# A change to a kernel

A Trainium2 kernel in Tile. Each change is traced through the code before it is run; then its result is given, and at the end why.

## The inputs

From the reference program:

~~~python
kernel_name = 'mk_conv_attn_hybrid_d2_conv_nhwc384_2615e8'
~~~

The reference program's inputs, by name, type and shape:

~~~text
x: float32 [4, 32, 32, 384]
L0_conv_w_q: float32 [384, 384]
L0_conv_b_q: float32 [384]
L0_conv_w_off0: float32 [3, 3, 64, 384]
L0_conv_b_off0: float32 [384]
L0_conv_ln_g: float32 [384]
L0_conv_ln_b: float32 [384]
L0_conv_w_offp: float32 [64, 2]
L0_conv_w_k: float32 [384, 384]
L0_conv_b_k: float32 [384]
L0_conv_w_v: float32 [384, 384]
L0_conv_b_v: float32 [384]
L0_conv_w_out: float32 [384, 384]
L0_conv_b_out: float32 [384]
L0_conv_rpe: float32 [63, 63, 6]
L1_attn_qkv_w: float32 [384, 1152]
L1_attn_qkv_b: float32 [1152]
L1_attn_proj_w: float32 [384, 384]
L1_attn_proj_b: float32 [384]
L1_attn_lambda_k1: float32 [12, 32]
L1_attn_lambda_v1: float32 [12, 32]
L1_attn_lambda_k2: float32 [12, 32]
L1_attn_lambda_v2: float32 [12, 32]
L1_ffn_gate_w: float32 [384, 4]
L1_ffn_gate_b: float32 [4]
L1_ffn_w1: float32 [4, 384, 1536]
L1_ffn_b1: float32 [4, 1536]
L1_ffn_w2: float32 [4, 1536, 384]
L1_ffn_b2: float32 [4, 384]
~~~

## The kernel

This version passes the check below. Parts that the changes do not touch are left out, as marked.

~~~python
import math
from contextlib import ExitStack
import numpy as np
import concourse.bass as bass
import concourse.tile as tile
from concourse import mybir
from concourse.masks import make_identity
from concourse._compat import with_exitstack
F32 = mybir.dt.float32
I32 = mybir.dt.int32
AF = mybir.ActivationFunctionType
ALU = mybir.AluOpType
AX = mybir.AxisListType
PSUM = bass.MemoryType.PSUM
DRAM = bass.MemoryType.DRAM
P = 128
B, HI, WI, NC = 4, 32, 32, 384
N = HI * WI
NB = N // P
CK = NC // P
G, GC = 6, 64
WP = WI + 2
NPIX = (HI + 1) * WP
# ... lines 24 to 76 left out
class Plan:
    LAG = 0.15
    def __init__(self, **bufs):
        self.bufs = bufs
        self.steps = []
    def step(self, name, engine, cost, rank, run, needs=(), takes=(), gives=(), lag=0.0, after=0.0, put=0.0):
        own = name[:-1] if isinstance(name, tuple) else name
        rank += SHIFT.get(group(name, engine), 0.0)
        takes, gives = ([t if isinstance(t, tuple) else (t, own) for t in g] for g in (takes, gives))
        self.steps.append((name, engine, cost, rank, run, list(needs), takes, gives, lag, after, put))
# ... lines 87 to 94 left out
    def emit(self, begin):
# ... lines 96 to 100 left out
        while any(left.values()):
# ... lines 102 to 111 left out
            name, e, cost, _, run, _, takes, gives, lag, _, put = best
# ... lines 113 to 115 left out
            for b, key in takes:
                held[b].append(key)
            for got in gives:
# ... lines 119 to 124 left out
def bc(ap, axis, n):
    dims = [list(d) for d in ap.ap]
    dims.insert(axis, [0, n])
    return bass.AP(ap.tensor, ap.offset, dims)
@with_exitstack
def body(
    ctx: ExitStack,
# ... lines 132 to 137 left out
):
    nc = tc.nc
    ctx.enter_context(nc.allow_non_contiguous_dma(reason="images and small vectors"))
    dram = ctx.enter_context(tc.tile_pool(name="dram", bufs=1, space=DRAM))
    const = ctx.enter_context(tc.tile_pool(name="const", bufs=1))
# ... lines 143 to 145 left out
    ident = const.tile([P, P], F32, tag="ident", name="ident")
    make_identity(nc, ident)
    ones = const.tile([P, P], F32, tag="ones", name="ones")
    nc.vector.memset(ones, 1.0)
    BK, BV, BQ, BO = CK, 2 * CK, 3 * CK, 4 * CK
    B1 = BO + G
    NROW = B1 + E_N * HC
    cols = const.tile([P, NROW], F32, tag="cols", name="cols")
# ... lines 154 to 159 stand in the diff
        for e in range(2):
            r0 = (2 * f + e) * 32
            nc.gpsimd.memset(pick[r0 : r0 + 1, f : f + 1], 1.0)
    token = ab.tile([P, 2], F32, tag="token", name="token")
    nc.gpsimd.memset(token, 0.0)
    widx = [ab.tile([P, NB, G], I32, tag=f"widx{b}", name=f"widx{b}") for b in range(B)]
    q_d = [dram.tile([CK, P, N], F32, tag=f"q_d{b}", name=f"q_d{b}") for b in range(B)]
    k_d = [dram.tile([CK, P, N], F32, tag=f"k_d{b}", name=f"k_d{b}") for b in range(B)]
    v_d = [dram.tile([N, NC], F32, tag=f"v_d{b}", name=f"v_d{b}") for b in range(B)]
    img = [dram.tile([G * NPIX, 2 * GC], F32, tag=f"img{b}", name=f"img{b}") for b in range(B)]
# ... lines 170 to 176 left out
    def row_bcast(dst, src):
        nc.scalar.dma_start(dst, bc(src, 0, P))
# ... lines 179 to 190 left out
    early_ctx = ExitStack()
    early = early_ctx.enter_context(tc.tile_pool(name="early", bufs=1))
# ... lines 193 to 197 left out
    shifts = [
        [ab.tile([P, CK], F32, tag=f"{n}{b}", name=f"{n}{b}") for n in ("gs", "gt")] for b in range(B)
    ]
    xss = {}
    def turn(pt, b, f, c):
        for j in range(4):
            nc.tensor.transpose(
                pt[:, j * P : (j + 1) * P], xss[b, f][:, j, c * P : (c + 1) * P], ident
# ... lines 206 to 221 left out
    def keys_copy(kt, ps, c):
        nc.scalar.activation(kt, ps, AF.Identity, scale=GC**-0.5, bias=cols[:, BK + c : BK + c + 1])
# ... lines 224 to 239 left out
    with tc.tile_pool(name="a_w", bufs=1) as aw, tc.tile_pool(name="a_1", bufs=1) as a1, tc.tile_pool(
        name="a_2", bufs=2
    ) as a2, tc.tile_pool(name="a_3", bufs=2) as a3, tc.tile_pool(name="a_s", bufs=2) as asm, tc.tile_pool(
        name="a_cv", bufs=1, space=PSUM
    ) as pcv, tc.tile_pool(name="a_mm", bufs=2, space=PSUM) as pmm, tc.tile_pool(
        name="a_tr", bufs=3, space=PSUM
    ) as ptr, tc.tile_pool(name="a_st", bufs=1, space=PSUM) as pst:
        by_hand = ExitStack()
        by_hand.enter_context(
# ... lines 249 to 255 left out
        K4 = NB // 2
        plan = Plan(tr=3, mm=2, cv=2, st=1, xin=3, xT=2, oT=2, o=2, pr=1, ga=4, xs00=1, xs01=1, xs10=1, xs11=1, xsT0=1, xsT1=1, kt=5, mv=3, off=3, w=3, pidx=5, w4=5, vt0=1, vt1=1, vt2=1, sh=1)
# ... lines 258 to 267 left out
        blank = a1.tile([P, K4, NC], F32, tag="pr", name="blank")
# ... lines 269 to 289 left out
        for hf in range(2):
            nc.scalar.dma_start(
                rows[BO : BO + G, hf * GC : (hf + 1) * GC], b_off0.rearrange("(g p) -> g p", p=GC)
            )
        wq = aw.tile([P, CK, NC], F32, tag="wq", name="wq")
        wc = aw.tile([P, 9, CK, GC], F32, tag="wc", name="wc")
        lng = aw.tile([P, NC], F32, tag="lng", name="lng")
        lnb = aw.tile([P, NC], F32, tag="lnb", name="lnb")
        wp = aw.tile([P, GC, 2], F32, tag="wp", name="wp")
# ... lines 299 to 309 left out
        for g in range(G):
            r0 = (g % 2) * GC
            step(
                ("wc", g), "SP", 1.5, 3,
                load(wc[r0 : r0 + GC, :, g // 2, :], w_taps[:, :, g * GC : (g + 1) * GC]),
# ... lines 315 to 317 left out
        def small_loads():
            for dst, src in (
                (lng, bc(ln_g, 0, P)), (lnb, bc(ln_b, 0, P)), (ref, c_ref), (base, c_base),
                (wp.rearrange("p c t -> p (c t)"), bc(w_offp.rearrange("c t -> (c t)"), 0, P)),
            ):
                nc.gpsimd.dma_start(dst, src)
        def small_parts():
            nc.vector.tensor_copy(refs, bc(ref[:, :, :], 2, G))
            for g in range(1, G // 2):
                nc.vector.tensor_copy(base[:, 1, 2 * g : 2 * g + 2], base[:, 1, 0:2])
            nc.vector.tensor_copy(starts, bc(base[:, 1, :], 1, NB))
# ... lines 329 to 331 left out
        step("small", "Pool", 14.0, 0, small_loads)
        step("parts", "DVE", 1.0, 5, small_parts, ["small"])
        def columns():
# ... lines 335 to 338 left out
            nc.vector.tensor_scalar(
                cols[:, BK : BK + CK], cols[:, BK : BK + CK], GC**-0.5, None, ALU.mult
# ... lines 341 to 443 left out
        for b in range(B):
            for f in range(2):
                step(
                    ("x", b, f), "SP", 3.3, (0, 2, 10, 14)[b], (lambda b=b, f=f: load_image(b, f)),
                    takes=[("xin", (b, f))], lag=1.6,
# ... lines 449 to 485 left out
        def group_norm(b):
# ... lines 487 to 533 left out
            edge = asm.tile([G, GC], F32, tag="edge", name=f"edge{b}")
# ... lines 535 to 537 left out
            for e in range(2):
                at = 0 if e == 0 else HI
                nc.sync.dma_start(iv[:, at, :, e, :], bc(edge[:, :], 1, WP))
                for side in (0, WP - 1):
                    nc.sync.dma_start(
                        iv[:, 1 - e : 1 - e + HI, side, e, :], bc(edge[:, :], 1, HI)
# ... lines 544 to 592 left out
        def convolved(b, f, c):
            at = places["cv"] = 1 - places.get("cv", 1)
            ps = [t[:, at, :] for t in pcv_s]
            for t in range(9):
                dy, dx = divmod(t, 3)
                for s in range(2):
                    half = slice(s * GC, (s + 1) * GC)
                    for h in range(2):
                        y0 = 16 * f + 8 * h + dy
                        nc.tensor.matmul(
                            ps[s][h * GC : (h + 1) * GC, :],
# ... lines 604 to 616 left out
            if (b, f) not in os_:
                os_[b, f] = a2.tile([P, K4, NC], F32, tag="o", name=f"o{b}_{f}")
            pt = ptr.tile([P, 2, 2, 2, GC], F32, tag="tr", name=f"pt_o{b}_{f}_{c}")
# ... lines 620 to 626 left out
            for s in range(2):
                nc.scalar.copy(
                    os_[b, f].rearrange("p (h j) c -> p j h c", h=2)[
                        :, :, :, c * P + s * GC : c * P + (s + 1) * GC
# ... lines 631 to 635 left out
        def offsets(b, k0, n):
            f, q0 = divmod(k0, K4)
            o = os_[b, f][:, q0 : q0 + n, :]
            blocks = slice(k0, k0 + n)
            def small(tag, *dims, dt=F32, bufs=3):
                t = asm.tile([P, K4, *dims], dt, tag=tag, bufs=bufs, name=f"{tag}{b}_{k0}")
                return t[:, :n]
            mv = small("omv", 2)
            for k in range(n):
                st = asm.tile([P, 6], F32, tag="bn", name=f"obn{b}_{k0 + k}")
                nc.vector.bn_stats(st, o[:, k, :])
                nc.vector.bn_aggr(mv[:, k, :], st)
            a = small("na")
            nc.vector.tensor_scalar(a, mv[:, :, 1], 0.001, None, ALU.add)
            yield
            r = small("nr")
            nc.scalar.activation(r, a, AF.Sqrt)
            yield
            newton(r, a, small("nt"))
            mr = small("omr")
# ... lines 656 to 662 left out
            nc.vector.tensor_tensor(o, o, bc(lng[:, :], 1, n), ALU.mult)
            yield
            nc.vector.tensor_tensor(o, o, bc(lnb[:, :], 1, n), ALU.add)
# ... lines 666 to 668 left out
            off = small("off", G, 2)
            for t_ in range(2):
                pr = a1.tile([P, K4, NC], F32, tag="pr", name=f"pr{b}_{t_}_{k0}")[:, :n]
                nc.vector.tensor_tensor(
                    pr.rearrange("p k (g c) -> p (k g) c", c=GC),
                    o.rearrange("p k (g c) -> p (k g) c", c=GC),
                    bc(wp[:, :, t_], 1, n * G),
# ... lines 676 to 678 left out
                nc.vector.tensor_reduce(
                    off[:, :, :, t_], pr.rearrange("p k (g c) -> p k g c", c=GC), AX.X, ALU.add
                )
                yield
            nc.scalar.activation(off, off, AF.Tanh)
            yield
            pos = small("pos", G, 2, bufs=9)
            nc.vector.scalar_tensor_tensor(pos, off, HI / 2.0, refs[:, blocks], ALU.mult, ALU.add)
            def floor(dst, src):
                i = small("fl_i", G, 2, dt=I32, bufs=1)
                nc.vector.tensor_copy(i, src)
                nc.vector.tensor_copy(dst, i)
                gt = small("fl_g", G, 2, bufs=1)
                nc.vector.tensor_tensor(gt, dst, src, ALU.is_gt)
                nc.vector.tensor_tensor(dst, dst, gt, ALU.subtract)
            w = small("w", G, 2)
            nc.vector.tensor_scalar(w, pos, 0.5, None, ALU.add)
            fl = small("fl", G, 2)
            floor(fl, w)
            nc.vector.tensor_scalar(fl, fl, 0.0, float(WP - 2), ALU.max, ALU.min)
            ad = small("ad", G, bufs=1)
# ... lines 700 to 706 stand in the diff
            nc.vector.tensor_tensor(w, w, fl, ALU.subtract)
# ... lines 708 to 714 stand in the diff
                        w4[:, :, :, s_, e], (w if s_ else w1_)[:, :, :, 0], (w if e else w1_)[:, :, :, 1],
                        ALU.mult,
                    )
            w4s.update({(b, k0 + k): w4[:, k] for k in range(n)})
            yield
            s = small("s", G, 2, bufs=1)
            nc.vector.tensor_scalar(s, pos, -1.0, 1.0, ALU.mult, ALU.add)
            nc.vector.tensor_scalar(s, s, float(-U_LO), float(F_N - 1 - U_LO), ALU.max, ALU.min)
            fs = small("fs", G, 2, bufs=1)
# ... lines 724 to 730 left out
            ad = small("ad2", G, bufs=1)
# ... lines 732 to 738 left out
        xss.update({
            (b, f): (spare, x0)[b % 2][:, 4 * f : 4 * f + 4, :] for b in range(B) for f in range(2)
        })
        def fetch(b, k):
            ga = a3.tile([P, G, 2, 2 * GC], F32, tag="ga", bufs=4, name=f"ga{b}_{k}")
            for g in range(G):
                nc.gpsimd.indirect_dma_start(
                    out=ga[:, g].rearrange("p s c -> p (s c)"),
                    out_offset=None,
                    in_=img[b][:, :],
                    in_offset=bass.IndirectOffsetOnAxis(
                        ap=pidxs[b, k][:, g : g + 1], axis=0
                    ),
                )
            gas[b, k] = ga
        def sampled(b, k):
            f, k4 = divmod(k, 4)
            ga = gas.pop((b, k))
            v = ga.rearrange("p g s (e c) -> p (g s e) c", c=GC)
            nc.vector.tensor_tensor(
                v, v, bc(w4s[b, k].rearrange("p g s e -> p (g s e)"), 2, GC), ALU.mult
            )
            d = a3.tile([P, G, 2 * GC], F32, tag="d", bufs=1, name=f"d{b}_{k}")
            nc.vector.tensor_tensor(d, ga[:, :, 0, :], ga[:, :, 1, :], ALU.add)
            nc.vector.tensor_tensor(
                xss[b, f][:, k4, :].rearrange("p (g c) -> p g c", c=GC),
                d[:, :, :GC], d[:, :, GC:], ALU.add,
# ... lines 766 to 790 left out
        for b in range(B):
            q_at, c_at, x_at = QUERIES[b], CONV[b], KEYS[b]
            before = QUERIES[b - 1] if b else 0
            for f in range(2):
                for c in every:
                    plan.chain(
                        ("T", b, f, c), channels(b, f, c),
                        [("PE", 0.65, before + 6.0 + f), ("ACT", 0.65, 3), ("DVE", 0.72, 3)],
                        {
                            0: {
                                "takes": ["tr"] + ([("xT", (b, f))] if c == 0 else []),
                                "gives": [("xin", (b, f))] if c == CK - 1 else [], "needs": [("x", b, f)] + ([("T", b, f, 0, 0)] if c else []),
                            },
                            1: {"gives": ["tr"]},
                        },
                    )
            plan.chain(
# ... lines 808 to 814 left out
                {
                    0: {"needs": [("T", b, f, c, 2) for f in range(2) for c in every] + [("grp", 1)]},
                    15: {"lag": 2.5}, 16: {"lag": 3.0},
                    **{i: {"takes": [("st", (b, i))]} for i in (1, 3, 5, 9, 13)},
                    **{i + 1: {"gives": [("st", (b, i))]} for i in (1, 3, 5, 9, 13)},
                },
            )
            for c in every if b == 0 else ():
                plan.chain(
                    ("H", c), next_row(c), [("PE", 0.5, -9), ("ACT", 0.3, 1)],
                    {
                        0: {"takes": ["mm"], "needs": [("S", 0, 12), "wq"]},
                        1: {"gives": ["mm"], "needs": [("cols", 1)]},
                    },
                )
            for f in range(2):
                for c in every:
                    plan.chain(
                        ("Q", b, f, c), queries(b, f, c),
                        [("PE", 2.8, q_at + f if b or f else -10), ("ACT", 1.4, 2), ("SP", 1.2, 5)],
                        {
                            0: {
                                "takes": ["mm"], "gives": [("xT", (b, f))] if c == CK - 1 else [],
                                "needs": [("S", b, 11 + f), "wq"] + ([("H", 2, 0)] if b == 0 and f else []),
                            },
                            1: {
                                "takes": ["kt"], "gives": ["mm"],
# ... lines 842 to 844 left out
                            2: {"gives": ["kt"], "lag": 2.5},
                        },
                    )
            for f in range(2):
                for c in every:
                    plan.chain(
# ... lines 851 to 855 left out
                        {
                            0: {
                                "takes": ["cv"],
# ... lines 859 to 861 left out
                            1: {"takes": ["oT"], "gives": ["cv"]},
                            2: {"takes": ["tr"] + ([("o", (b, f))] if c == 0 else []), "gives": ["oT"],
                                "needs": [("C", b, f, 0, 2)] if c else [],
                            },
                            3: {"gives": ["tr"]},
                        },
                    )
                sizes = (K4 // 2, K4 // 2) if b == f == 0 else (K4,)
                for i, n in enumerate(sizes):
                    k0, r = K4 * f + i * n, n / K4
                    o_done, at = i == len(sizes) - 1, 3 + b + 2 * i - (2 if b == f == 0 else 0)
                    plan.chain(
                        ("N", b, k0), offsets(b, k0, n),
# ... lines 875 to 881 left out
                        {
                            0: {
                                "needs": [("C", b, f, c, 3) for c in every] + ["parts"],
                                "takes": [("mv", (b, k0))],
                            },
                            2: {"gives": [("mv", (b, k0))]},
                            7: {"takes": [("pr", (b, k0, 0)), ("off", (b, k0))]},
                            8: {"gives": [("pr", (b, k0, 0))]},
                            9: {
                                "takes": [("pr", (b, k0, 1))], "gives": [("o", (b, f))] if o_done else [],
# ... lines 892 to 902 stand in the diff
                        ("G", b, k), "Pool", 8.6, 1 + b + 0.01 * k, (lambda b=b, k=k: fetch(b, k)),
                        [("N", b, k0, 12), ("S", b, 16)] + [("rec", b, i) for i in range(2 * G)]
                        + [("G", b - 1, i) for i in range(NB) if b]
                        + [("G", b, i) for i in range(k0) if b == B - 2],
                        takes=[("ga", (b, k))], gives=[("pidx", (b, k0))] if done else [],
                    )
                    step(("L", b, k), "queue", 0.0, 0, lambda: None, [("G", b, k)], lag=2.6)
                    step(
                        ("M", b, k), "DVE", 3.4, 2.2 + b, (lambda b=b, k=k: sampled(b, k)),
                        [("L", b, k), ("N", b, k0, 13)] + ([("M", b, k - 1)] if k % K4 else []),
                        takes=[(f"xs{b % 2}{f}", (b, f))] if k % K4 == 0 else [],
                        gives=[("ga", (b, k))] + ([("w4", (b, k0))] if done else []),
# ... lines 915 to 917 left out
                for c in every:
                    plan.chain(
                        ("X", b, f, c), turned(b, f, c),
                        [("PE", 0.65, x_at + 10 * f - 1), ("ACT", 0.85, 2)],
                        {
                            0: {
                                "takes": ["tr"] + ([(f"xsT{f}", (b, f))] if c == 0 else []),
                                "gives": [(f"xs{b % 2}{f}", (b, f))] if c == CK - 1 else [],
# ... lines 926 to 928 left out
                            1: {"gives": ["tr"]},
# ... lines 930 to 933 left out
                for c in every:
                    plan.chain(
                        ("K", b, f, c), keys(b, f, c),
                        [("PE", 2.8, x_at + 10 * f + (0.5, 1.5, 3.5)[c]), ("ACT", 0.75, 2), ("SP", 1.2, 5)],
                        {
                            0: {"takes": ["mm"], "needs": [("X", b, f, i, 1) for i in every] + ["wk"]},
                            1: {"takes": ["kt"], "gives": ["mm"]}, 2: {"gives": ["kt"], "lag": 2.5},
                        },
                    )
                for k4 in range(4):
                    plan.chain(
                        ("V", b, f, k4), values_(b, f, k4),
                        [("PE", 2.1, x_at + 10 * f + (4.5, 5.5, 7, 8)[k4]), ("ACT", 0.55, 2), ("SP", 0.9, 5)],
                        {
                            0: {
                                "takes": ["mm"], "gives": [(f"xsT{f}", (b, f))] if k4 == 3 else [],
                                "needs": [("X", b, f, i, 1) for i in every] + ["wv"],
                            },
                            1: {"takes": [(f"vt{k4 % 3}", (b, f, k4))], "gives": ["mm"]},
                            2: {"gives": [(f"vt{k4 % 3}", (b, f, k4))], "lag": 2.5},
# ... lines 954 to 956 left out
        by_hand.close()
    def layer_norm(pool, small, x, b, name, tag="ln"):
        mv = small.tile([P, NB, 2], F32, tag="mv", name=f"{name}mv{b}")
        for k in range(NB):
            st = small.tile([P, 6], F32, tag="bn", name=f"{name}bn{b}_{k}")
            nc.vector.bn_stats(st, x[:, k, :])
            nc.vector.bn_aggr(mv[:, k, :], st)
        r = rstd_of(small, mv[:, :, 1], 1e-5, [P, NB], f"{name}r{b}")
# ... lines 965 to 969 left out
            yield k, t
    def load_early():
        nc.sync.dma_start(x0, x1_d[0].rearrange("(k p) c -> p k c", p=P))
        nc.sync.dma_start(qkvw, qkv_w.rearrange("(a p) d -> p a d", p=P))
        nc.sync.dma_start(bkv, bc(qkv_b[NC : 3 * NC], 0, P))
    with tc.tile_pool(name="b_w", bufs=1) as bwp, tc.tile_pool(name="b_qkv", bufs=2) as bq, tc.tile_pool(
        name="b_win", bufs=4
# ... lines 977 to 984 stand in the diff
        bo = bwp.tile([P, NC], F32, tag="bo", name="bo")
        units = [(b, h) for b in range(B) for h in range(G)]
        ao = {}
        heads = {}
        HALF = [slice(e * GC, (e + 1) * GC) for e in range(2)]
        FULL = [slice(f * 512, (f + 1) * 512) for f in range(2)]
        SYNC = mybir.DependencyInfo(mybir.DependencyClass.Sync, mybir.DependencyReason.DATA)
        KP = NB // 2
        NP = KP * len(units)
        def load_qk(u):
            b, h = u
            c, r0 = h // 2, (h % 2) * GC
            q = bq.tile([P, N], F32, tag="q", name=f"q{b}_{h}")
            k = bq.tile([P, NB, GC], F32, tag="k", name=f"k{b}_{h}")
            ks = k_d[b][c][r0 : r0 + GC, :].rearrange("p (a e j) -> p a e j", e=2, j=GC)
            for e in range(2):
                nc.sync.dma_start(q[HALF[e], :], q_d[b][c][r0 : r0 + GC, :])
                nc.sync.dma_start(k[HALF[e]], ks[:, :, 1 - e, :])
            return q, k
        def load_v(i):
            b, h = units[i]
            v = bq.tile([P, NB, GC], F32, tag="v", name=f"v{b}_{h}")
            nc.sync.dma_start(
                v, v_d[b][:, h * GC : (h + 1) * GC].rearrange("(k p) c -> p k c", p=P)
# ... lines 1009 to 1012 left out
        def rows_of(p, e):
            return slice(free_rows(2 * (p % KP) + e), HI)
        wholes = {}
        state = {}
        def fetch_windows(p):
            if p < NP:
                b, h = units[p // KP]
                for e in range(2):
                    nb = 2 * (p % KP) + e
                    win = bwin.tile([P, WROWS * WIN], F32, tag="win", name=f"win{b}_{h}_{nb}")
                    nc.gpsimd.indirect_dma_start(
                        out=win[:, : (WROWS - free_rows(nb)) * WIN],
                        out_offset=None,
                        in_=tables[h // 2][:, :],
# ... lines 1027 to 1032 stand in the diff
        def upper(p, e):
            if p < NP:
                whole = bt.tile([P, HI, WIN], F32, tag="t", name=f"t{p}_{e}")
                z = rows_of(p, e).start
                if z:
                    nc.gpsimd.memset(whole[:, :z, :], 0.0)
                t, wholes[p, e] = whole[:, rows_of(p, e), :], whole
                n = t.shape[1] * WIN
# ... lines 1041 to 1045 left out
        def lower(p, e):
            if p < NP:
                tf = ts[p, e].rearrange("p y x -> p (y x)")
                state["gate"] = nc.vector.scalar_tensor_tensor(
# ... lines 1050 to 1056 left out
        def lower_beside(p, e):
            if p < NP:
# ... lines 1059 to 1062 left out
                tc.add_manual_dep(i_.ins, state["gate"].ins.name, SYNC, reason="beside the readings of PSUM")
        def left(p, e):
            if p < NP:
                o = bo_.tile([P, GC], F32, tag="o", bufs=4, name=f"o{p}_{e}")
                nc.scalar.activation(o, twice, AF.Copy, scale=weight(p, e, 2))
                os_[p, e] = o
        def scores(p, step):
            if p >= NP:
                return
            i, kp = divmod(p, KP)
            if step == 0:
                if kp == 0 and i:
                    qk[i] = load_qk(units[i])
                pss[p] = bps.tile([P, 2, N], F32, tag="s", name=f"ps{p}")
# ... lines 1077 to 1080 left out
            for f in range(2):
                at = slice(FULL[f].start + (free_rows(2 * kp + d) * WI if f == 0 else 0), FULL[f].stop)
                z = free_rows(2 * kp + e) * WI if f == 0 else 0
                for q_at in ([slice(0, z), slice(z, 512)] if z and step else [FULL[f]]):
                    for r in range(2):
                        made.append(nc.tensor.matmul(
                            ps[HALF[1 - r], e, q_at], k[HALF[r], 2 * kp + e, :], q[HALF[r], q_at],
# ... lines 1088 to 1122 left out
        def running(p):
            if p < NP:
                i, kp = divmod(p, KP)
                if kp == 1:
                    ms[i] = bm.tile([P, 2, N], F32, tag="m", bufs=1, name=f"m{i}")
                if kp:
                    nc.vector.tensor_tensor(ms[i], Ss[p - 1] if kp == 1 else ms[i], Ss[p], ALU.max)
                if kp == KP - 1:
                    nc.vector.tensor_tensor(ms[i][:, 0, :], ms[i][:, 0, :], ms[i][:, 1, :], ALU.max)
        def highest(i, part):
            if i >= len(units):
                return
            if part == 0:
                pm = bps.tile([P, NB, P], F32, tag="x", name=f"pm{i}")
# ... lines 1137 to 1144 left out
        def spread(i, part):
            if not 0 <= i < len(units):
                return
            if part == 0:
                col = nms.pop(i)
                pb = bps.tile([P, N], F32, tag="x", name=f"pb{i}")
                for j in range(NB):
                    a = col[:, j : j + 1]
                    nc.tensor.transpose(
                        pb[:, j * P : (j + 1) * P],
                        bass.AP(a.tensor, a.offset, [list(a.ap[0]), [0, P]]),
# ... lines 1156 to 1163 left out
        def minus(p):
            if 0 <= p < NP:
                cols_ = slice(0, own.get(p, N))
                at_ = Ss[p][:, :, cols_]
                state["gate"] = nc.vector.tensor_tensor(at_, at_, bc(pbss[p // KP][:, cols_], 1, 2), ALU.add)
        def minus_rest(p):
            if 0 <= p < NP and p % KP:
                own[p] = c_ = N - (288 if toadd and p % KP == KP - 1 else 448)
                at_ = Ss[p][:, :, c_:]
                i_ = nc.gpsimd.tensor_tensor(at_, at_, bc(pbss[p // KP][:, c_:], 1, 2), ALU.add)
                tc.add_manual_dep(i_.ins, state["gate"].ins.name, SYNC, reason="beside the readings of PSUM")
# ... lines 1175 to 1177 left out
        def values(p, part, blocks=range(2)):
            if not 0 <= p < NP:
                return
            i, kp = divmod(p, KP)
            if kp == 0 and part == 0:
                pos[i] = [bps.tile([P, 512], F32, tag=f"o{g}", name=f"po{i}_{g}") for g in range(2)]
            first, last = kp == 0, kp == KP - 1
            for e in blocks:
                for f in range(2):
                    if part == 0:
                        nc.tensor.matmul(
                            pos[i][0][HALF[f], :],
                            vs[i][:, 2 * kp + e, :],
# ... lines 1191 to 1203 left out
            if part == 1:
                del Ss[p]
        def out_of(p):
            i, kp = divmod(p, KP)
            if 0 <= p < NP and kp == KP - 1:
                avs[i] = av = by.tile([P, 2, 512], F32, tag="av", bufs=1, name=f"av{i}")
# ... lines 1210 to 1215 left out
        def to_queries(i, part):
# ... lines 1217 to 1219 left out
            r0 = (h % 2) * GC
            if part == 0:
                pr = bps.tile([P, 2, 512], F32, tag="x", name=f"pr{i}")
# ... lines 1223 to 1232 left out
                state["pr"] = pr
            else:
                pr = state.pop("pr")
# ... lines 1236 to 1239 left out
                nc.vector.tensor_tensor(
                    heads[b].rearrange("p (f j) c -> p j f c", f=2)[:, :, :, r0 : r0 + GC],
                    pr[:, 0].rearrange("p (j f c) -> p j f c", f=2, c=GC),
                    bc(ri.rearrange("p (j f) -> p j f", f=2), 3, GC),
                    ALU.mult,
                )
        waiting = []
# ... lines 1247 to 1253 stand in the diff
            if part == 0:
                for b, k in waiting:
                    if (b, k) not in fetched:
                        fetched[b, k] = xk = fetch_rows(b, k)
                        toadd.append(xk)
                        return
            else:
                while toadd:
                    xk = toadd.pop()
                    i_ = nc.gpsimd.tensor_tensor(xk, xk, bo, ALU.add)
                    tc.add_manual_dep(i_.ins, state["gate"].ins.name, SYNC, reason="beside the readings of PSUM")
        def to_channels(i, part):
# ... lines 1266 to 1268 left out
            if part == 0:
                pi = bps.tile([P, N], F32, tag="x", name=f"pi{i}")
                for j in range(NB):
                    nc.tensor.transpose(pi[:, j * P : (j + 1) * P], heads[b][:, j, :], ident)
                state["pi"] = pi
            else:
# ... lines 1275 to 1277 left out
                nc.scalar.activation(
                    ao[b][:, h // 2, :], state.pop("pi"), AF.Identity, bias=cols[:, at_ : at_ + 1]
# ... lines 1280 to 1282 left out
        def project(part):
            if part == 0:
# ... lines 1285 to 1287 left out
                xk = fetched.pop((b, k))
                py = bps.tile([P, 512], F32, tag="x", name=f"y{b}_{k}")
                products(py, b, k, range(CK))
                state["y"] = b, k, xk, py
            elif part == 1 and "y" in state:
                b, k, xk, py = state.pop("y")
                nc.vector.tensor_tensor(xk, py[:, :NC], xk, ALU.add)
                nc.sync.dma_start(x1_d[b][k * P : (k + 1) * P, :], xk)
# ... lines 1296 to 1300 left out
        def last_pieces(part):
            if part == 0 and late and not fetched:
                what, b, f, at = late.pop(0)
                pl = bps.tile([P, 2, 512], F32, tag="x", name=f"pl{len(late)}")
# ... lines 1305 to 1312 left out
                state["late"] = what, b, f, at, pl
            elif part == 1 and "late" in state:
                what, b, f, at, pl = state.pop("late")
# ... lines 1316 to 1334 left out
        def add_rows_of(k, py):
            xk = fetched.pop((B - 1, k))
            nc.vector.tensor_tensor(xk, py[:, :NC], xk, ALU.add)
            nc.sync.dma_start(x1_d[B - 1][k * P : (k + 1) * P, :], xk)
        measured = []
        def moments(n):
            if not measured:
                state["mv"] = bm.tile([P, NB, 2], F32, tag="mv", bufs=1, name="c_lnmv0")
            for k in range(len(measured), len(measured) + n):
                st = bm.tile([P, 6], F32, tag="bn", name=f"c_lnbn0_{k}")
                nc.vector.bn_stats(st, x0[:, k, :])
                nc.vector.bn_aggr(state["mv"][:, k, :], st)
                measured.append(k)
        def tokens():
            mv = state["mv"]
# ... lines 1350 to 1359 left out
        def turn_first(turned, n, tag):
            pt = bps.tile([P, n, 512], F32, tag=tag, name=f"c_tr0_{tag}")
# ... lines 1362 to 1377 left out
        ):
# ... lines 1379 to 1384 left out
            nc.sync.dma_start(bo, bc(b_out, 0, P))
# ... lines 1386 to 1396 left out
            for g in range(NP):
                i, kp = divmod(g, KP)
                if kp == 0:
# ... lines 1400 to 1410 left out
                if kp == KP - 1:
                    below(g + 2, 1)
                if kp:
                    running(g)
                    if kp == 2:
# ... lines 1416 to 1421 left out
                if kp == 2:
                    to_channels(i - 2, 0)
                    to_channels(i - 2, 1)
                if g == NP - 1:
                    begun = bps.tile([P, 4, 512], F32, tag="s", name="y_begun")
                    for k in range(2):
                        products(begun[:, k, :], B - 1, k, range(CK - 1))
                if kp == KP - 1:
# ... lines 1430 to 1435 left out
                if kp == 0:
                    out_of(g - 5)
                elif kp == 1:
                    to_queries(i - 2, 0)
                if kp % 2 == 0:
                    last_pieces(0)
                    project(0)
                for e in range(2):
                    if kp == KP - 1 and e == 1:
# ... lines 1445 to 1450 stand in the diff
                if g < NP:
                    if kp >= 2:
                        next_rows(1)
# ... lines 1454 to 1462 stand in the diff
                    for k in range(3 * (g - NP + 3), 3 * (g - NP + 4)):
                        fetched[B - 1, k] = xk = fetch_rows(B - 1, k)
                        toadd.append(xk)
            moments(3)
            last = len(units) - 1
            begun = [begun[:, k, :] for k in range(4)]
            spread(last, 0)
            spread(last, 1)
            for part in range(2):
                values(NP - 5, part)
# ... lines 1473 to 1479 left out
            for k in (6, 7):
                fetched[B - 1, k] = xk = fetch_rows(B - 1, k)
                toadd.append(xk)
            products(begun[3], B - 1, 3, range(CK - 1))
            for part in range(2):
                values(NP - 4, part)
            minus(NP - 2)
            weights_of(NP - 2)
            for part in range(2):
                values(NP - 3, part)
# ... lines 1490 to 1492 left out
            for p in range(NP - 2, NP):
                for part in range(2):
                    values(p, part)
# ... lines 1496 to 1510 left out
            py = bps.tile([P, 2, 512], F32, tag="x", name="y_x_4")
# ... lines 1512 to 1517 left out
            py = bps.tile([P, 4, 512], F32, tag="s", name="y_s_6")
# ... lines 1519 to 1524 left out
    ab_ctx.close()
    xpool = early_ctx.enter_context(tc.tile_pool(name="x", bufs=1))
# ... lines 1527 to 1530 left out
    cw = early_ctx.enter_context(tc.tile_pool(name="c_w", bufs=1))
# ... lines 1532 to 1534 left out
    nc.sync.dma_start(bproj, bc(proj_b, 0, P))
    gm = cw.tile([P, CK, P], F32, tag="gm", name="gm")
    nc.sync.dma_start(gm, bc(c_gauss, 1, CK))
    lam = []
    for n, (lk, lv) in enumerate(((lam_k1, lam_v1), (lam_k2, lam_v2))):
        lt = []
        for src in (lk, lv):
            t = cw.tile([P, CK, D1], F32, tag=f"lam{len(lt)}", name=f"lam{n}_{len(lt)}")
            for c in range(CK):
                nc.sync.dma_start(t[:, c, :], bc(src[4 * c : 4 * c + 4, :], 1, D1))
# ... lines 1545 to 1555 left out
    nc.vector.tensor_tensor(gm, gm, bc(lf[:, :], 2, P), ALU.mult)
    for b in range(1, B):
        nc.sync.dma_start(xb[b], x1_d[b].rearrange("(k p) c -> p k c", p=P))
    dw0 = ctx.enter_context(tc.tile_pool(name="d_w0", bufs=1, side="right"))
    wsum = ctx.enter_context(tc.tile_pool(name="d_wa", bufs=1, side="right"))
    ds0 = ctx.enter_context(tc.tile_pool(name="d_s0", bufs=1, side="right"))
    rt = ctx.enter_context(tc.tile_pool(name="rt", bufs=1, side="right"))
# ... lines 1563 to 1576 left out
    tok = rt.tile([P, NB], I32, tag="tok", name="tok")
# ... lines 1578 to 1589 left out
    num_i = rt.tile([1, 16], I32, tag="num_i", name="num_i")
    nc.gpsimd.iota(num_i, pattern=[[1, 16]], base=0, channel_multiplier=0)
    nc.vector.tensor_copy(num, num_i)
    btab = rt.tile([1, N_BLK, 2], I32, tag="btab", name="btab")
# ... lines 1594 to 1608 left out
    def tokens_of(j, small):
# ... lines 1610 to 1612 left out
        en = small.tile([P, 4, 4], F32, tag="en", bufs=4, name=f"en{i}")
        nc.sync.dma_start(
            en[:, : size // P, :], tab_d[bass.DynSlice(r, size), :].rearrange("(p k) c -> p k c", p=P)
        )
        return dict(j=j, i=i, size=size, b=b, en=en)
    def gather(d, small, behind=None):
        i, b = d["i"], d["b"]
        d["ei"] = ei = ds0.tile([P, 4, 2], I32, tag="ei", bufs=4, name=f"ei{i}")
# ... lines 1621 to 1624 left out
        d["xr"] = xr = small.tile([P, 4, NC], F32, tag="xr", name=f"xr{i}")
        return [
            nc.gpsimd.indirect_dma_start(
                out=xr[:, k, :],
                out_offset=None,
                in_=tn_d[: (b + 1) * N, :],
                in_offset=bass.IndirectOffsetOnAxis(ap=ei[:, k, 0:1], axis=0),
# ... lines 1632 to 1634 left out
    def first_weights(d, pool, small):
# ... lines 1636 to 1638 left out
        nc.sync.dma_start(
            t1, w1[bass.DynSlice(e, 1)].rearrange("o (a p) d -> p (o a) d", p=P)
        )
        d["b1"] = c1_ = small.tile([P, HC], F32, tag="b1c", name=f"b1c{i}")
        nc.sync.dma_start(c1_, b1_d[bass.DynSlice(e, 1)].rearrange("o p a -> (o p) a"))
# ... lines 1644 to 1656 left out
        for _ in first_sums_steps(d, half):
# ... lines 1658 to 1673 left out
    with tc.tile_pool(name="c_1", bufs=1) as c1, tc.tile_pool(name="c_2", bufs=2) as c2, tc.tile_pool(
        name="c_s", bufs=2
    ) as cs:
# ... lines 1677 to 1686 left out
        def gate(b):
# ... lines 1688 to 1786 left out
            def entries():
                made = []
                for k in range(NB):
                    for s_ in range(2):
                        i_ = nc.gpsimd.indirect_dma_start(
                            out=tab_d[:, :],
                            out_offset=bass.IndirectOffsetOnAxis(ap=slots[s_][:, k : k + 1], axis=0),
                            in_=ent[b][:, k, s_, :],
                            in_offset=None,
# ... lines 1796 to 1854 left out
        state = {}
# ... lines 1856 to 1983 left out
    with tc.tile_pool(name="d_w1", bufs=1) as dw1, tc.tile_pool(name="d_s1", bufs=1) as ds1, tc.tile_pool(
        name="d_2", bufs=2
    ) as d2p, tc.tile_pool(name="d_h", bufs=1) as dh:
# ... lines 1987 to 2031 left out
        def rows_so_far(d):
            i = d["i"]
            d["rows"] = rows = d2p.tile([P, 4, NC], F32, tag="rows", bufs=1, name=f"rows{i}")
            return [
                nc.gpsimd.indirect_dma_start(
                    out=rows[:, s_, :],
                    out_offset=None,
                    in_=out_r[: (d["b"] + 1) * N, :],
                    in_offset=bass.IndirectOffsetOnAxis(ap=d["ei"][:, s_, 0:1], axis=0),
# ... lines 2041 to 2054 left out
        def store_rows(d, tiles):
            for s_ in tiles:
                i_ = nc.gpsimd.indirect_dma_start(
                    out=out_r,
                    out_offset=bass.IndirectOffsetOnAxis(ap=d["ei"][:, s_, 1:2], axis=0),
                    in_=d["rows"][:, s_, :],
                    in_offset=None,
# ... lines 2062 to 2254 left out
        read, sums, written = rows_so_far(first), second_sums(first, 0) + second_sums(first, 1), last_entries()
# ... lines 2256 to 2333 left out
~~~

## The check

Each version is built for the chip and then run in the instruction-level simulator with its race detector on. The run must end, and the outputs must be finite and agree with the reference within bounds. A version can fail by a data race, a semaphore race, a deadlock, NaN or inf, wrong values, a read of memory that it has not written, or a refusal by the build. The simulator fills memory that was never written with NaN and refuses most reads of bytes that still belong to an earlier tile. Tile gives a tile its slot at its first write; tiles of one tag take their slots in the order in which the code first writes them, while other ready work may be reordered; a deadlock over slots is found when the kernel is built.

## Change 1, to the kernel above

~~~diff
--- before.py
+++ after.py
@@ -154,6 +154,8 @@
     ab_ctx = ExitStack()
     ab = ab_ctx.enter_context(tc.tile_pool(name="ab", bufs=1, side="right"))
     bw = [ab.tile([P, NB, G, 4], F32, tag=f"bw{b}", name=f"bw{b}") for b in range(B)]
+    last_at = ab.tile([P, NB // 2, G], I32, tag="last_at", name="last_at")
+    last_w = ab.tile([P, NB // 2, G, 2, 2], F32, tag="last_w", name="last_w")
     pick = ab.tile([P, 2], F32, tag="pick", name="pick")
     nc.gpsimd.memset(pick, 0.0)
     for f in range(2):
@@ -700,7 +702,8 @@
             nc.vector.scalar_tensor_tensor(
                 ad, fl[:, :, :, 1], float(WP), fl[:, :, :, 0], ALU.mult, ALU.add
             )
-            pidx = small("pidx", G, dt=I32, bufs=5)
+            kept = (b, k0) == (B - 1, K4)
+            pidx = last_at if kept else small("pidx", G, dt=I32, bufs=5)
             nc.vector.tensor_tensor(pidx, ad, bc(base[:, 0, :], 1, n), ALU.add)
             pidxs.update({(b, k0 + k): pidx[:, k] for k in range(n)})
             yield
@@ -708,7 +711,7 @@
             nc.vector.tensor_scalar(w, w, 0.0, 1.0, ALU.max, ALU.min)
             w1_ = small("w1", G, 2, bufs=1)
             nc.vector.tensor_scalar(w1_, w, -1.0, 1.0, ALU.mult, ALU.add)
-            w4 = small("w4", G, 2, 2, bufs=5)
+            w4 = last_w if kept else small("w4", G, 2, 2, bufs=5)
             for s_ in range(2):
                 for e in range(2):
                     nc.vector.tensor_tensor(
@@ -892,11 +895,17 @@
                                 "needs": [("N", b, k0 - n, 9)] if i else [],
                             },
                             10: {"gives": [("pr", (b, k0, 1))]},
-                            12: {"gives": [("off", (b, k0))], "takes": [("w", (b, k0)), ("pidx", (b, k0))]},
-                            13: {"gives": [("w", (b, k0))], "takes": [("w4", (b, k0))]},
+                            12: {
+                                "gives": [("off", (b, k0))],
+                                "takes": [("w", (b, k0))] + ([] if (b, k0) == (B - 1, K4) else [("pidx", (b, k0))]),
+                            },
+                            13: {
+                                "gives": [("w", (b, k0))],
+                                "takes": [] if (b, k0) == (B - 1, K4) else [("w4", (b, k0))],
+                            },
                         },
                     )
-                for k in range(4 * f, 4 * f + 4):
+                for k in range(4 * f, 4 * f + 4) if (b, f) != (B - 1, 1) else ():
                     k0 = k // sizes[0] * sizes[0]
                     done = (k + 1) % sizes[0] == 0
                     step(
@@ -977,8 +986,10 @@
     ) as bwin, tc.tile_pool(name="b_t", bufs=4) as bt, tc.tile_pool(name="b_o", bufs=2) as bo_, tc.tile_pool(
         name="b_s", bufs=6
     ) as bS, tc.tile_pool(name="b_m", bufs=2) as bm, tc.tile_pool(name="b_ao", bufs=1) as bao, tc.tile_pool(
-        name="b_y", bufs=3
-    ) as by, tc.tile_pool(name="b_ps", bufs=1, space=PSUM) as bps:
+        name="b_y", bufs=1
+    ) as by, tc.tile_pool(name="b_ps", bufs=1, space=PSUM) as bps, ExitStack() as by_turns:
+        top = {"g": tc.tile_pool(name="b_g", bufs=1)}
+        top["g"] = by_turns.enter_context(top["g"])
         wo = bwp.tile([P, CK, NC], F32, tag="wo", name="wo")
         twice = bwp.tile([P, GC], F32, tag="twice", name="twice")
         nc.vector.tensor_tensor(twice, ident[:, :GC], ident[:, GC:], ALU.add)
@@ -1027,6 +1038,32 @@
                         in_offset=bass.IndirectOffsetOnAxis(ap=widx[b][:, nb, h : h + 1], axis=0),
                     )
                     wins[p, e] = win
+        LAST = KP
+        def sample(j, part):
+            if part < 3:
+                if part == 0:
+                    state["ga"] = top["g"].tile([P, G, 2, 2 * GC], F32, tag="ga", name=f"ga{B - 1}_{KP + j}")
+                ga = state["ga"]
+                for h in range(2 * part, 2 * part + 2):
+                    nc.gpsimd.indirect_dma_start(
+                        out=ga[:, h].rearrange("p s c -> p (s c)"),
+                        out_offset=None,
+                        in_=img[B - 1][:, :],
+                        in_offset=bass.IndirectOffsetOnAxis(ap=last_at[:, j, h : h + 1], axis=0),
+                    )
+                return
+            ga = state["ga"]
+            if part == 3:
+                v = ga.rearrange("p g s (e c) -> p (g s e) c", c=GC)
+                nc.vector.tensor_tensor(
+                    v, v, bc(last_w[:, j].rearrange("p g s e -> p (g s e)"), 2, GC), ALU.mult
+                )
+            else:
+                nc.vector.tensor_tensor(ga[:, :, 0, :], ga[:, :, 0, :], ga[:, :, 1, :], ALU.add)
+                nc.vector.tensor_tensor(
+                    xss[B - 1, 1][:, j, :].rearrange("p (g c) -> p g c", c=GC),
+                    ga[:, :, 0, :GC], ga[:, :, 0, GC:], ALU.add,
+                )
         def weight(p, e, i):
             b, h = units[p // KP]
             return bw[b][:, 2 * (p % KP) + e, h, i : i + 1]
@@ -1247,7 +1284,7 @@
         fetched = {}
         toadd = []
         def fetch_rows(b, k):
-            xk = by.tile([P, NC], F32, tag="xk", bufs=8, name=f"xk{b}_{k}")
+            xk = top["x"].tile([P, NC], F32, tag="xk", name=f"xk{b}_{k}")
             nc.sync.dma_start(xk, xs_in[b, k * P : (k + 1) * P, :])
             return xk
         def next_rows(part):
@@ -1445,6 +1482,8 @@
                         lower_beside(g + 2, e)
                     else:
                         lower(g + 2, e)
+                if kp < 2 and 0 < i <= LAST:
+                    sample(i - 1, 3 + kp)
                 if kp == KP - 1:
                     highest(i, 1)
                 minus_rest(g - 3)
@@ -1454,9 +1493,14 @@
                     if kp in (1, 2):
                         next_rows(0)
                 fetch_windows(g + 4)
+                if i < LAST and kp < 3:
+                    sample(i, kp)
                 if g == NP - 2:
                     moments(3)
                 right(g + 1)
+                if g == LAST * KP + 1:
+                    by_turns.close()
+                    top["x"] = by_turns.enter_context(tc.tile_pool(name="b_x", bufs=8))
                 if g == 15 * KP:
                     load_early()
                 if g in (NP - 3, NP - 2):
~~~

### Trace

1. The diff in order.
- `ab` gains `last_at` [128, 4, 6] I32 and `last_w` [128, 4, 6, 2, 2] F32.
- In `offsets`, `pidx` and `w4` become those tiles when `(b, k0) == (3, 4)`.
- The plan drops the `pidx` and `w4` takes of that chain and drops the four `G`, `L` and `M` steps of `(3, 1)`.
- Pool `b_y` goes from `bufs=3` to 1. Pool `b_g` (bufs=1) is opened under the stack `by_turns`.
- The new `sample(j, part)` has gather parts 0 to 2, multiply part 3 and add part 4. It keeps its tile in `state["ga"]`.
- `fetch_rows` takes `xk` from `top["x"]`.
- The loop gains two `sample` calls and, at g = 17, the swap of `b_g` for `b_x` (bufs=8).

2. Shapes of the kept tiles. For b = 3, f = 1, `sizes` is `(K4,)`, so k0 = 4 and n = 4. `last_at` has 4 blocks by 6 groups of I32, as `small("pidx", G, dt=I32)[:, :n]` had. `last_w` has the dims of `small("w4", G, 2, 2)`. Writers: `nc.vector.tensor_tensor(pidx, ad, ...)` covers all of `last_at`, and the four `(s_, e)` multiplies cover all of `last_w`. The `ab` pool closes only at `ab_ctx.close()`, after the windows phase. These operands close.

3. Space. `last_at` adds 96 bytes per partition and `last_w` adds 384. `b_g` holds one tile of 6*2*128*4 = 6144 bytes, and `b_x` later holds 8*1536 = 12288, which is what the old `xk` tag held in `b_y`. The whole total cannot be formed from the printed pools, but growth is small. `by_turns` is the last context of the `with`, so closing `b_g` and opening `b_x` keeps the stack order.

4. Is `top["x"]` present at the first `fetch_rows`? It appears after `if g == LAST * KP + 1`, at g = 17. `next_rows` fetches for entries of `waiting`, and a batch's heads finish only after six units, whose `to_channels(i - 2, ...)` comes in unit 7 or so, g about 30. The lines that fill `waiting` are left out; nothing printed brings it earlier.

5. Gather operands. `nc.gpsimd.indirect_dma_start` writes `ga[:, h]` (256 floats per partition) with one index per partition, `last_at[:, j, h : h + 1]`. This is the form of `fetch`, from the same `img[B - 1]`. The Trainium skill's DMA page gives indirect DMA to GPSIMD, and the destination is SBUF. Legal. Parts 0, 1 and 2 cover heads 0-1, 2-3 and 4-5, so a tile is complete only after part 2.

6. The loop by hand, with KP = 4, LAST = 4. In each trip the first call is `if kp < 2 and 0 < i <= LAST: sample(i - 1, 3 + kp)` and the later one is `if i < LAST and kp < 3: sample(i, kp)`.
- g = 0 (i 0, kp 0): `sample(0, 0)` makes ga3_4, sets `state["ga"]` to it, gathers heads 0-1.
- g = 1: `sample(0, 1)` gathers heads 2-3.
- g = 2: `sample(0, 2)` gathers heads 4-5.
- g = 3: nothing.
- g = 4 (i 1, kp 0): `sample(0, 3)` multiplies ga3_4 by `last_w[:, 0]`. Later in the same trip `sample(1, 0)` runs.
- g = 5 (i 1, kp 1): `sample(0, 4)`, then `sample(1, 1)`.

7. Question: which tile does `sample(0, 4)` at g = 5 hold? It executes `ga = state["ga"]`. At g = 4, `sample(1, 0)` executed `state["ga"] = top["g"].tile([P, G, 2, 2 * GC], F32, tag="ga", ...)`. So the name now stands for ga3_5, not ga3_4. The weighted products of ga3_4 lose their only reference before the add.

8. What is in ga3_5 at that point? Only `sample(1, 0)` has written it, heads 0 and 1. Heads 2-3 come from `sample(1, 1)`, which stands later in trip 5, and heads 4-5 from `sample(1, 2)` at g = 6. The add is `nc.vector.tensor_tensor(ga[:, :, 0, :], ga[:, :, 0, :], ga[:, :, 1, :], ALU.add)` and it reads all six heads. In `b_g` with `bufs=1`, ga3_5 takes the single slot of ga3_4, so heads 2 to 5 of it are bytes last written under ga3_4.

9. Could the scheduler put the gathers first? Dependencies follow the traced order: the add is traced before `sample(1, 1)`, so the gather of heads 2-3 is a later write to bytes the add touches and must follow it. No reordering supplies the missing heads.

10. Does the single slot hang? ga3_4 has as its last accessor the multiply of g = 4, traced before the first write of ga3_5, so its release does not wait on anything later. ga3_5 gets the slot and the build goes on. No cycle here.

11. A middle and the last trip. At g = 9, `sample(1, 4)` meets ga3_6 with two heads gathered; at g = 13, `sample(2, 4)` meets ga3_7 likewise. At g = 16, i = 4 is not below LAST, so no new tile is made and `sample(3, 3)` and `sample(3, 4)` both see ga3_7. Only j = 3 keeps its tile, though ga3_7 was already half summed at g = 13.

12. Remaining places. `last_pieces(0)` is called from g = 0 on, and if its first pieces turn `xss[3, 1]` they would read batch 1's rows in `x0`; the contents and order of `late` are left out, so this stays open. `b_y` at `bufs=1`: its printed tag `av` already had one slot.

13. Weighing. The read in step 8 happens on every schedule: the add at g = 5 reads four heads of a tile that has been written in two, over a slot of an earlier tile, and the simulator refuses it. The wrong sums behind it would come only later, and the stale `xss` of step 12 is not settled. The forecast is a failure by a read of bytes that the tile never wrote.

Verdict before the run: it reads memory that it has not written, or goes out of bounds (chance of passing: 3 in 100).

### Result

The version read memory that it had not written, or went out of bounds.

~~~text
RuntimeError: Attempt to read data for sbuf tensor ga3_5_4319 (id: 555) accessed memory that's potentially conflicting with
  - ga3_4_4089 (line 1045, id: 521)
~~~

## Trying a fix

Steps 7 and 8 found it: ga3_5_4319 (id 555) is read, and its unwritten heads overlie ga3_4_4089 (line 1045, id 521). Each tile needs its add before the next tile's first gather. Gathers move to kp 1 to 3; step 12's open order is closed too.

~~~diff
--- before.py
+++ after.py
@@ -1337,5 +1337,5 @@
             late += [("k", b, f, c) for c in range(CK)] + [("v", b, f, (k4, k4 + 1)) for k4 in (0, 2)]
         def last_pieces(part):
-            if part == 0 and late and not fetched:
+            if part == 0 and late and not fetched and "x" in top:
                 what, b, f, at = late.pop(0)
                 pl = bps.tile([P, 2, 512], F32, tag="x", name=f"pl{len(late)}")
@@ -1494,6 +1494,6 @@
                         next_rows(0)
                 fetch_windows(g + 4)
-                if i < LAST and kp < 3:
-                    sample(i, kp)
+                if i < LAST and kp:
+                    sample(i, kp - 1)
                 if g == NP - 2:
                     moments(3)
~~~

At g = 5 the add of ga3_4 now precedes the first gather of ga3_5; the last add stands at g = 17, before the close. Late pieces, likely readers of xss[3, 1], now wait for b_x and start at g = 18. The risk is their number: only about eleven even trips look free before load_early at g = 60 reloads x0. Other uses of that half in left-out lines could still give wrong values. Chance of passing: 66 in 100.

The patched version produced NaN or inf.

~~~text
NonfiniteError: k_d3_96 has 16384 nan elements, 50%
~~~

### A second try, on top of the first

The run shows the first fault gone and the patch of step 12's open order too broad. k_d3_96 has 16384 nan elements, 50%: a load of `ks[:, :, 1 - e, :]` in `load_qk` covers 64 * 8 * 64 = 32768 elements, so half of one was never stored. Likely this is the f = 1 half of batch 3, whose pieces had not been issued. The added `"x" in top` held every late piece until g = 18, and `not fetched` then left about eleven even trips. The tuple `what, b, f, at` suggests that `late` also holds pieces of other halves, which do not need the moved samples. A repair has to hold only pieces of (3, 1) and let the others run from g = 0. The guard can read both numbers from `late[0]`; the order of the list stays.

~~~diff
--- before.py
+++ after.py
@@ -1337,5 +1337,5 @@
             late += [("k", b, f, c) for c in range(CK)] + [("v", b, f, (k4, k4 + 1)) for k4 in (0, 2)]
         def last_pieces(part):
-            if part == 0 and late and not fetched and "x" in top:
+            if part == 0 and late and not fetched and (late[0][1:3] != (B - 1, 1) or "x" in top):
                 what, b, f, at = late.pop(0)
                 pl = bps.tile([P, 2, 512], F32, tag="x", name=f"pl{len(late)}")
~~~

Pieces of other halves regain the trips before g = 18, and those of (3, 1) follow the last add at g = 17. Seven even trips, 18 to 30, precede the likely first row fetch, with a few more before g = 60. The risk is the left-out list: if (3, 1) stands at its head or holds about twelve pieces, k_d3 or v_d3 is again read unwritten. Exactly half missing fits a list that starts with (3, 0). Chance of passing: 62 in 100.

The patched version passed the check.

The run confirms the new gather order and that the first try's guard was too broad; the patched version was not run on a chip. The shift cures the fault. The narrower guard rests on a guess about which halves `late` holds and in what order; no run shows that it is needed. The `late +=` line printed in the diffs adds five pieces for a half, so the second try's figure of about twelve for (3, 1) has no support in it. The guard looks only at `late[0]`, so until g = 18 a piece of (3, 1) at the head would also hold back the pieces behind it. The gathers move from kp = 0 to 2 to kp = 1 to 3, so the next item's first gather comes after the older item's add.

## Why change 1 failed

A name kept in `state` means the newest tile, and most reads of a new tile where its bytes still belong to an earlier tile are refused; the first is in the code, the second in the stated check. Before the change `gas[b, k]` kept each tile under its own key, and one call of `fetch` filled all six heads.

The first try's guard brought a second fault: a load of a DRAM tile finds only what stores traced before it wrote, so a piece held back too long is missing. The lines that fill `late` and store its pieces are mostly left out, so this is inferred from the NaN in half of the load and from the pass with the narrower guard.

By the code change 1 would also give wrong values on a chip (not run): heads 0-1 of the item j = 0 (block 4 of batch 3) would be unweighted sums from the next block.

The trace in hindsight. The forecast was right, and by the real cause. Steps 7 and 8 decided it: the rebound name, the four missing heads and the single slot. Step 10's finding that the slot does not hang agrees with a build that went on to the simulator.

Step 4 rested on the left-out lines that fill `waiting`. Step 12 left `late` open. The runs do not show that its pieces needed to be held: holding all of them brought the NaN, and the patched version, which holds the list only while a piece of (3, 1) is at its head, passed.

To carry over. When a pipelined loop keeps its tile under one shared name and runs one item's last stages beside the next item's first, list the calls of each trip in order and check that the name is not rebound before the older item's last stage.
